# A change to a kernel

A Trainium2 kernel in raw Bass. Each change is traced through the code before it is run; then its result is given, and at the end why.

## The kernel

This version passes the check below. Parts that the changes do not touch are left out, as marked.

~~~python
from contextlib import ExitStack
import numpy as np
import concourse.bass as bass
from concourse import mybir
F32 = mybir.dt.float32
F32R = mybir.dt.float32r
BF16 = mybir.dt.bfloat16
U32 = mybir.dt.uint32
ALU = mybir.AluOpType
ACT = mybir.ActivationFunctionType
AX_X = mybir.AxisListType.X
P = 128
B, S, C = 4, 1024, 128
H, D = 16, 8
J, G = 4, 4
ROWS = P // J
TB = S // P
TT = B * TB
QB = 64
NBLK = S // QB
WIN = 64
PAD = WIN // 2
EXT_A = S + 2 * PAD
KEYS_A = 2 * QB
SPAN_A = P + 2 * PAD
NG = 8
KEYS_B = QB + NG
EXT_B = NBLK * KEYS_B
SPAN_B = 2 * KEYS_B
GLOBALS = [int(v) for v in np.linspace(0, S - 1, NG).astype(np.int64)]
E, F = 8, 512
FC = F // P
SCALE = float(D) ** -0.5
EPS = 1e-5
MASKED = -1e30
def constants():
# ... lines 37 to 52 left out
        own = same & (chan // D % G == g)
# ... lines 54 to 57 left out
    cols = np.zeros((P, 2), np.float32)
    cols[:, 1] = np.arange(P) % ROWS == 3 * D
    heads = np.zeros((P, H), np.float32)
    heads[np.arange(P), 4 * ((np.arange(P) // D) % G) + np.arange(P) // ROWS] = 1
    stack = np.zeros((P, G), np.float32)
    stack[np.arange(P), (np.arange(P) // D) % G] = 1
    sums = np.broadcast_to(np.repeat(np.eye(G), D, axis=1).reshape(1, G * ROWS), (P, G * ROWS))
    experts = np.tile(np.arange(E, dtype=np.float32), (P, 1))
    table = np.concatenate([np.eye(P, dtype=np.float32), cols, heads, stack, experts, sums], axis=1)
    return masks.astype(np.float32), picks.reshape(P, -1).astype(np.float32), np.ascontiguousarray(table.astype(np.float32))
class Token:
    def __init__(self, sem_name, amount):
        self.sem_name, self.amount, self.waited, self.value = sem_name, amount, False, None
class Queues:
    ENGINES = ("sync", "tensor", "vector", "scalar", "gpsimd")
    def __init__(self):
        self.steps = {e: [] for e in self.ENGINES}
    def add(self, engine, stage, after, amount, instruction, *operands, **options):
        token = Token(f"{engine}_{stage}", amount)
        self.steps[engine].append((instruction, operands, options, after, token))
        return token
    def play(self, nc, ctx, block):
        for steps in self.steps.values():
            for _, _, _, after, _ in steps:
                for token in after:
                    if token is not None:
                        token.waited = True
        sems, count = {}, {}
        for engine in self.ENGINES:
            for *_, token in self.steps[engine]:
                if token.waited:
                    name = token.sem_name
                    if name not in sems:
                        sems[name] = ctx.enter_context(nc.semaphore(name))
                    count[name] = count.get(name, 0) + token.amount
                    token.value = count[name]
        def run(engine):
            def body(eng):
                reached = {}
                for instruction, operands, options, after, token in self.steps[engine]:
                    for t in after:
                        if t is not None and reached.get(t.sem_name, 0) < t.value:
                            eng.wait_ge(sems[t.sem_name], t.value)
                            reached[t.sem_name] = t.value
                    ins = instruction(*operands, **options)
                    if token.waited:
                        ins.then_inc(sems[token.sem_name], token.amount)
            return body
        block.sync(run("sync"))
        block.tensor(run("tensor"))
        block.vector(run("vector"))
        block.scalar(run("scalar"))
        block.gpsimd(run("gpsimd"))
def build(nc, x_in, w_a, bo_a, w_b, b_b, b_cols_in, gate_w, w1, w2, masks_in, picks_in, table_in, out):
    Q = Queues()
    def pe(stage, after, instruction, *operands, **options):
        return Q.add("tensor", stage, after, 1, instruction, *operands, **options)
    def dve(stage, after, instruction, *operands, **options):
        return Q.add("vector", stage, after, 1, instruction, *operands, **options)
    def act(stage, after, instruction, *operands, **options):
        return Q.add("scalar", stage, after, 1, instruction, *operands, **options)
    def pool(stage, after, instruction, *operands, **options):
        return Q.add("gpsimd", stage, after, 1, instruction, *operands, **options)
    n_dma = [0]
    def dma(name, dst, src, *after):
        n_dma[0] += 1
        return Q.add("sync", f"{name}_{n_dma[0]}", after, 16, nc.sync.dma_start, dst, src)
    with ExitStack() as ctx:
        def sb(name, shape, dt=F32):
            return ctx.enter_context(nc.sbuf_tensor(name, shape, dt))
        x = sb("x", [P, TT, C])
        xn = sb("xn", [P, TB, C])
        ext = sb("ext", [P, EXT_B])
        kst = sb("kst", [P, G, EXT_B], F32R)
        qst = sb("qst", [P, G, S], F32R)
        hi = sb("hi", [P, 2, 512], F32R)
        lo = sb("lo", [P, 2, 512], F32R)
        picks = sb("picks", [P, 2, 2, G, P], F32R)
        kpl = sb("kpl", [P, S])
        v = sb("v", [P, NBLK, C])
        pt = sb("pt", [P, 2, J, G * P])
        rden = sb("rden", [P, 2, P])
        on = sb("on", [P, 2, G * P])
        mx = sb("mx", [P, J, G, TB])
        mxT = sb("mxT", [P, P], F32R)
# ... lines 143 to 145 left out
        b_cols = sb("b_cols", [P, 2])
        gate = sb("gate", [P, E])
        w1_sb = sb("w1_sb", [P, E, F])
        w2_sb = sb("w2_sb", [P, E, FC, C])
        masks = sb("masks", [P, SPAN_A + KEYS_A + SPAN_B + TB * KEYS_B + P], BF16)
        table = sb("table", [P, P + 2 + H + G + E + G * ROWS])
        power = sb("power", [P, TB])
        stats = sb("stats", [P, TB, 6])
        mv = sb("mv", [P, TB, 2])
        veps = sb("veps", [P, TB])
        rstd = sb("rstd", [P, TB])
        gq = sb("gq", [P, NG])
        gbd = sb("gbd", [P, H, NG])
        gp = sb("gp", [P, S])
        gs = sb("gs", [P, 4])
        gpT = sb("gpT", [QB, NBLK, P])
        gsel = sb("gsel", [P, H, NG])
        gout = sb("gout", [P, NG])
        xnT = sb("xnT", [P, S])
        hT = sb("hT", [P, 2, FC, 512])
        logits = sb("logits", [P, TB, E])
        top = sb("top", [P, TB, 8])
        topi = sb("topi", [P, TB, 8], U32)
        topf = sb("topf", [P, TB, 2])
        wdif = sb("wdif", [P, TB, 1])
        wexp = sb("wexp", [P, TB, 1])
        wsum = sb("wsum", [P, TB, 1])
        wtop = sb("wtop", [P, 2, TB, 1])
        hot = sb("hot", [P, 2, TB, E])
        cw = sb("cw", [P, TB, E])
        bank = [ctx.enter_context(nc.psum_tensor(f"bank{i}", [P, 512], F32)) for i in range(8)]
        freed = [[] for _ in range(8)]
        at = 0
# ... lines 179 to 183 left out
        eye = table[:, 0:P]
        no_bias, one_row = table[:, P:P + 1], table[:, P + 1:P + 2]
        at = P + 2
        table_ap = []
        for n in (H, G, E, G * ROWS):
            table_ap.append(table[:, at:at + n])
            at += n
        head_of, stack_of, iota_e, stack_sums = table_ap
        stack_sums = stack_sums.rearrange("p (g c) -> p g c", g=G)
        x_dram = x_in.rearrange("b (t p) c -> b p t c", p=P)
        out_dram = out.rearrange("b (t p) c -> b p t c", p=P)
        got_x = [dma("x", x[:, b * TB:(b + 1) * TB, :], x_dram[b]) for b in range(1)]
        got_table = dma("table", table[:], table_in)
# ... lines 197 to 204 left out
        got_gate = dma("gate", gate[:], gate_w)
        got_w1 = dma("w1", w1_sb[:], w1.rearrange("e c f -> c e f"))
        got_w2 = dma("w2", w2_sb[:], w2.rearrange("e (k f) c -> f e k c", f=P))
        got_w.append(dma("wb", w_attn[1][:], w_b.rearrange("m c e -> c m e")))
        got_bo.append(dma("bo", b_nat[:, 1, :], b_b[3:4, :].broadcast_to([P, C])))
        got_bias = dma("bv", b_nat[:, 2, :], b_b[2:3, :].broadcast_to([P, C]))
        got_cols = dma("bcols", b_cols[:], b_cols_in)
        power_set = dve("power", [], nc.vector.memset,
            power[:], -0.5)
        got_masks = dve("masks", [masks_landed], nc.vector.tensor_copy, masks[:], staged)
        got_picks = act("picks", [picks_landed], nc.scalar.copy,
            picks[:].rearrange("p m h g n -> p (m h g n)"), staged_picks)
        out_set = []
        for l in range(2):
            for g in range(G):
                last = pool("wout", [got_w[l], got_table], nc.gpsimd.tensor_scalar,
                    w_out[l][:, g, :], w_attn[l][:, 3, :], stack_of[:, g:g + 1], None, ALU.mult)
            out_set.append(last)
        x_ready = [[got_x[b]] for b in range(B)]
        def layer_norm(b):
            tiles = range(TB)
            for t in tiles:
                st = dve("bn", [*x_ready[b]], nc.vector.bn_stats,
                    stats[:, t, :], x[:, b * TB + t, :])
            for t in tiles:
                ag = dve("agg", [st], nc.vector.bn_aggr,
                    mv[:, t, :], stats[:, t, :])
            ve = dve("veps", [ag, *rstd_read], nc.vector.tensor_scalar,
                veps[:], mv[:, :, 1], EPS, None, ALU.add)
            rs = pool("rstd", [ve, power_set], nc.gpsimd.tensor_tensor,
                rstd[:], veps[:], power[:], ALU.pow)
            done = []
            for t in tiles:
                done.append(dve("norm", [rs, *xn_read], nc.vector.tensor_scalar,
                    xn[:, t, :], x[:, b * TB + t, :], mv[:, t, 0:1], rstd[:, t:t + 1], ALU.subtract, ALU.mult))
            rstd_read[:] = [done[-1]]
            return done
        rstd_read, xn_read = [], []
        def transposed(normed, dst_of, *dst_free):
            copies = []
            for c in range(TB // 4):
                bk = 6 + c % 2
                for t in range(4 * c, 4 * c + 4):
                    tr = pe("xT", [normed[t], got_table, *freed[bk]], nc.tensor.transpose,
                        bank[bk][:, (t % 4) * P:(t % 4 + 1) * P], xn[:, t, :], eye)
                copies.append(act("xT", [tr, *dst_free], nc.scalar.copy,
                    dst_of(c), bank[bk][:].rearrange("p (n q) -> p n q", q=QB)))
                freed[bk] = [copies[-1]]
            xn_read[:] = [tr]
            return copies
        last_use = {"ext": [], "kst": [], "qst": [], "v": [], "on": [[], []], "mxT": [], "xnT": [], "pt": [[got_masks], [got_picks]],
                    "rden": [[], []], "hT": [[], []], "kpl": [], "hi": [[], []]}
        def attention(l, b):
            keys, ext_n, span = ((KEYS_A, EXT_A, SPAN_A), (KEYS_B, EXT_B, SPAN_B))[l]
            step = (QB, KEYS_B)[l]
            normed = layer_norm(b)
            if l == 0:
                body = lambda c: ext[:, PAD + 512 * c:PAD + 512 * c + 512].rearrange("p (n q) -> p n q", q=QB)
            else:
                body = lambda c: ext[:, 0:EXT_B].rearrange("p (n k) -> p n k", k=KEYS_B)[:, 8 * c:8 * c + 8, 0:QB]
# ... lines 265 to 280 left out
            chunks += [(1, at, min(512, ext_n - at), ext[:, at:min(at + 512, ext_n)]) for at in range(0, ext_n, 512)]
            def plain(i):
                m, at, n, view = chunks[i]
                bk, r = 4 + i % 2, i % 2
# ... lines 285 to 293 left out
                return ld
            def spread(i, split):
                m, at, n, _ = chunks[i]
                r, dst = i % 2, (qst, kst)[m]
# ... lines 298 to 340 left out
            for t in range(TB):
                for gp2 in range(G // 2):
# ... lines 343 to 364 left out
            neg = dve("neg", [tr, *last_use["mxT"]], nc.vector.tensor_scalar,
                mxT[:], bank[7][:, 0:P], -1.0, None, ALU.mult)
            freed[7] = [neg]
            rows = [dma("mrow", qst[j * ROWS + 3 * D:j * ROWS + 3 * D + 1, :, :].rearrange("o g s -> o (g s)")
                        .rearrange("o (r q) -> o r q", q=P).bitcast(F32), mxT[32 * j:32 * j + 32, :].bitcast(F32),
                        neg, mm)
                    for j in range(J)]
            last_use["mxT"] = rows
            biased = pool("bo", [*normed, got_bo[l]], nc.gpsimd.tensor_tensor,
                          x[:, b * TB:(b + 1) * TB, :], x[:, b * TB:(b + 1) * TB, :],
                          b_nat[:, l:l + 1, :].broadcast_to([P, TB, C]), ALU.add)
            def numerators(t):
                r2 = t % 2
                mask = mask_ap["a_exp"] if l == 0 else mask_ap["b_exp"][:, t * KEYS_B:(t + 1) * KEYS_B]
# ... lines 379 to 400 left out
                return exps
            def values(t, exps):
                r2 = t % 2
                nb, db = 4 + 2 * r2, 5 + 2 * r2
                num, den = bank[nb], bank[db]
                for j in range(J):
                    c = slice(j * ROWS, (j + 1) * ROWS)
                    for g in range(G):
                        mm = pe("den", [exps[j], got_table, *freed[db]], nc.tensor.matmul,
                                den[c, 0:P], stack_sums[0:keys, g, :], pt[0:keys, r2, j, g * P:(g + 1) * P],
                                start=g == 0, stop=g == G - 1, skip_group_check=True, tile_position=(0, c.start))
                rc = dve("rden", [mm], nc.vector.reciprocal, rden[:, r2, :], den[:, 0:P])
                freed[db] = [rc]
                for h in range(2):
                    for j in range(J):
                        c = slice(j * ROWS, (j + 1) * ROWS)
                        pcol = pt[0:keys, r2, j, :].rearrange("p (g b q) -> p g b q", g=G, b=2)[:, :, h, :]
                        ncol = num[c, :].rearrange("p (g b q) -> p g b q", g=G, b=2)[:, :, h, :]
                        mm = pe("pv", [v_set, *freed[nb]], nc.tensor.matmul,
                                ncol, v[0:keys, 2 * t + h, c], pcol, start=h == 0, stop=h == 1,
                                skip_group_check=True, tile_position=(0, c.start))
                last_use["pt"][r2] = [mm]
                on_set = dve("on", [mm, rc, *last_use["on"][r2]], nc.vector.tensor_tensor,
                             on[:, r2, :].rearrange("p (g q) -> p g q", g=G),
                             num[:].rearrange("p (g q) -> p g q", g=G),
                             rden[:, r2:r2 + 1, :].broadcast_to([P, G, P]), ALU.mult)
                freed[nb] = [on_set]
                for i, pos in enumerate(GLOBALS if l else []):
                    if pos // P == t:
                        on_set = dve("gput", [on_set, *g_done], nc.vector.tensor_copy,
                                     on[:, r2, :].rearrange("p (g q) -> p g q", g=G)[:, :, pos % P],
                                     gout[:, i:i + 1].broadcast_to([P, G]))
                return mm, on_set
            def output(t, on_set):
                r2 = t % 2
                nb = 4 + 2 * r2
                for g in range(G):
                    wo = pe("wo", [on_set, out_set[l]], nc.tensor.matmul,
                            bank[nb][:, 0:C], on[:, r2, g * P:(g + 1) * P], w_out[l][:, g, :], start=g == 0,
                            stop=g == G - 1)
                last_use["on"][r2] = [wo]
                rs = dve("resid", [wo, biased], nc.vector.tensor_tensor,
                         x[:, b * TB + t, :], x[:, b * TB + t, :], bank[nb][:, 0:C], ALU.add)
                freed[nb] = [rs]
                return rs
# ... lines 446 to 455 left out
        def global_queries(b, ext_full, v_set):
            for c in range(S // 512):
                bk = 4 + c % 2
                src = ext[:, 0:EXT_B].rearrange("p (n k) -> p n k", k=KEYS_B)[:, 8 * c:8 * c + 8, 0:QB]
                mm = pe("gk", [*freed[bk]], nc.tensor.matmul,
                    bank[bk][:], w_attn[1][:, 1, :], src, start=True, stop=True)
                kp = act("gk", [mm, got_cols], nc.scalar.activation,
                    kpl[:, 512 * c:512 * c + 512], bank[bk][:], ACT.Identity, bias=b_cols[:, 1:2])
                freed[bk] = [kp]
            mm = pe("gq", [*freed[6]], nc.tensor.matmul,
                bank[6][:, 0:NG], w_attn[1][:, 0, :], ext[:, QB:KEYS_B], start=True, stop=True)
            gqd = dve("gq", [mm, got_cols], nc.vector.tensor_scalar,
# ... lines 468 to 473 left out
            for c in range(2):
                mm = pe("gs", [bd, kp, *freed[c]], nc.tensor.matmul,
                    bank[c][:], gbd2, kpl[:, 512 * c:512 * c + 512], start=True, stop=True)
                g1 = dve("gmax", [mm], nc.vector.reduce_max,
                    gs[:, c:c + 1], bank[c][:], AX_X)
            g2 = dve("gmax", [g1], nc.vector.tensor_tensor,
                gs[:, 2:3], gs[:, 0:1], gs[:, 1:2], ALU.max)
# ... lines 481 to 495 left out
                    tr = pe("gT", [g6, *freed[c]], nc.tensor.transpose,
                        bank[c][0:QB, i * P:(i + 1) * P], gp[:, n * QB:(n + 1) * QB], eye)
# ... lines 498 to 506 left out
            freed[6] = [sl]
            return [dve("gout", [sl], nc.vector.reduce_sum,
                gout[:], gsel[:].rearrange("p h n -> p n h"), AX_X)]
        def ffn(b, last):
            normed = layer_norm(b)
            xT = transposed(normed, lambda c: xnT[:, 512 * c:512 * c + 512].rearrange("p (n q) -> p n q", q=QB),
                            *last_use["xnT"])
            for t in range(TB):
                mm = pe("gate", [*xT, got_gate, *freed[7]], nc.tensor.matmul,
                    bank[7][:, t * E:(t + 1) * E], xnT[:, t * P:(t + 1) * P], gate[:], start=t == 0,
                    stop=t == TB - 1, skip_group_check=True)
            lg = dve("gate", [mm], nc.vector.tensor_copy,
                logits[:], bank[7][:, 0:TB * E] .rearrange("p (t n) -> p t n", t=TB))
            freed[7] = [lg]
            for t in range(TB):
                tp = dve("top", [lg], nc.vector.max,
                    top[:, t, :], logits[:, t, :])
            for t in range(TB):
                ti = dve("topi", [tp], nc.vector.max_index,
                    topi[:, t, :], top[:, t, :], logits[:, t, :])
            tf = dve("topf", [ti], nc.vector.tensor_copy,
                topf[:], topi[:, :, 0:2])
            wd = dve("wdif", [ti], nc.vector.tensor_tensor,
                wdif[:], top[:, :, 1:2], top[:, :, 0:1], ALU.subtract)
            we = act("wexp", [wd], nc.scalar.activation,
                wexp[:], wdif[:], ACT.Exp)
            ws = dve("wsum", [we], nc.vector.tensor_scalar,
                wsum[:], wexp[:], 1.0, None, ALU.add)
            wa = dve("wtop", [ws], nc.vector.reciprocal,
                wtop[:, 0], wsum[:])
            wb = dve("wtop", [wa], nc.vector.tensor_tensor,
                wtop[:, 1], wexp[:], wtop[:, 0], ALU.mult)
            iota3 = iota_e.rearrange("p (o n) -> p o n", o=1).broadcast_to([P, TB, E])
            for i in range(2):
                ho = dve("hot", [tf], nc.vector.tensor_tensor,
                    hot[:, i], iota3, topf[:, :, i:i + 1].broadcast_to([P, TB, E]), ALU.is_equal)
            for i in range(2):
                hw = dve("hotw", [ho, wb], nc.vector.tensor_tensor,
                    hot[:, i], hot[:, i], wtop[:, i].broadcast_to([P, TB, E]), ALU.mult)
            cwd = dve("cw", [hw], nc.vector.tensor_tensor,
                cw[:], hot[:, 0], hot[:, 1], ALU.add)
            n = 0
            pending = None
            def second(c, ex, r, gelu):
                bk = 4 + r
                for k in range(FC):
                    for i in range(4):
                        mm = pe("w2", [gelu[k], got_w2, *freed[bk]], nc.tensor.matmul,
                            bank[bk][:, i * C:(i + 1) * C], hT[:, r, k, i * P:(i + 1) * P], w2_sb[:, ex, k, :],
                            start=k == 0 and i == 0, stop=k == FC - 1, skip_group_check=True)
                last_use["hT"][r] = [mm]
                for i in range(4):
                    t = 4 * c + i
                    rs = dve("moe", [mm, cwd, moe_prev.get(t)], nc.vector.scalar_tensor_tensor,
                        out=x[:, b * TB + t, :], in0=bank[bk][:, i * C:(i + 1) * C], scalar=cw[:, t, ex:ex + 1],
                        in1=x[:, b * TB + t, :], op0=ALU.mult, op1=ALU.add)
                    moe_prev[t] = rs
                freed[bk] = [rs]
                return rs
            moe_prev = {}
            for c in range(S // 512):
                for ex in range(E):
                    r = n % 2
                    gelu = []
                    for k in range(FC):
                        bk = k
                        mm = pe("w1", [got_w1, *xT, *freed[bk]], nc.tensor.matmul,
                            bank[bk][:], w1_sb[:, ex, k * P:(k + 1) * P], xnT[:, 512 * c:512 * c + 512],
                            start=True, stop=True)
                        ge = act("gelu", [mm, *last_use["hT"][r]], nc.scalar.activation,
                            hT[:, r, k, :], bank[bk][:], ACT.Gelu)
                        freed[bk] = [ge]
                        gelu.append(ge)
                    if pending:
                        second(*pending)
                    pending = (c, ex, r, gelu)
                    n += 1
            rs = second(*pending)
            last_use["xnT"] = [mm]
            x_ready[b] = [rs]
            if last:
                stores.append(dma("store", out_dram[b], x[:, b * TB:(b + 1) * TB, :], rs))
        stores = []
        for l in range(2):
            for b in range(B):
                attention(l, b)
                ffn(b, l == 1)
        Q.add("sync", "end", stores, 1, nc.sync.drain)
        block = ctx.enter_context(nc.Block())
        Q.play(nc, ctx, block)
def kernel(**inputs):
    import concourse.bacc as bacc
    from concourse.bass_utils import run_bass_kernel_spmd
    a = {k: np.asarray(v) for k, v in inputs.items()}
    def heads(w):
        return w.reshape(*w.shape[:-1], G, J, D).swapaxes(-3, -2).reshape(w.shape)
    masks, picks, table = constants()
    pa, pb = "L0_attn_a_", "L0_attn_b_"
    b_cols = np.stack([heads(a[pb + n]) for n in ("bq", "bk")], axis=1)
# ... lines 606 to 621 left out
    for name, arr in arrays.items():
        arrays[name] = np.ascontiguousarray(arr)
        args.append(nc.dram_tensor(name, arr.shape, mybir.dt.from_np(arr.dtype), kind="ExternalInput").ap())
    args.append(nc.dram_tensor("out", (B, S, C), F32, kind="ExternalOutput").ap())
# ... lines 626 to 628 left out
~~~

## The check

Each version is built for the chip and then run in the instruction-level simulator with its race detector on. The run must end, and the outputs must be finite and agree with the reference within bounds. A version can fail by a data race, a semaphore race, a deadlock, NaN or inf, wrong values, a read of memory that it has not written, or a refusal by the build. The simulator fills memory that was never written with NaN and refuses most reads of bytes that still belong to an earlier tile.

## Change 1, to the kernel above

~~~diff
--- before.py
+++ after.py
@@ -6,6 +6,7 @@
 F32R = mybir.dt.float32r
 BF16 = mybir.dt.bfloat16
 U32 = mybir.dt.uint32
+I32 = mybir.dt.int32
 ALU = mybir.AluOpType
 ACT = mybir.ActivationFunctionType
 AX_X = mybir.AxisListType.X
@@ -30,6 +31,12 @@
 GLOBALS = [int(v) for v in np.linspace(0, S - 1, NG).astype(np.int64)]
 E, F = 8, 512
 FC = F // P
+U = 2
+UT = TT // U
+TOP = 2
+ST = UT * TOP + E - 1
+LOT = 3
+assert ST % LOT == 0
 SCALE = float(D) ** -0.5
 EPS = 1e-5
 MASKED = -1e30
@@ -62,8 +69,11 @@
     stack = np.zeros((P, G), np.float32)
     stack[np.arange(P), (np.arange(P) // D) % G] = 1
     sums = np.broadcast_to(np.repeat(np.eye(G), D, axis=1).reshape(1, G * ROWS), (P, G * ROWS))
+    before = (np.arange(P)[:, None] < np.arange(P)[None, :]).astype(np.float32)
+    slot_tiles = np.tile(np.arange(ST, dtype=np.float32), (P, 1))
     experts = np.tile(np.arange(E, dtype=np.float32), (P, 1))
-    table = np.concatenate([np.eye(P, dtype=np.float32), cols, heads, stack, experts, sums], axis=1)
+    table = np.concatenate([np.eye(P, dtype=np.float32), cols, heads, stack, experts, sums, before, slot_tiles],
+                           axis=1)
     return masks.astype(np.float32), picks.reshape(P, -1).astype(np.float32), np.ascontiguousarray(table.astype(np.float32))
 class Token:
     def __init__(self, sem_name, amount):
@@ -95,10 +105,14 @@
             def body(eng):
                 reached = {}
                 for instruction, operands, options, after, token in self.steps[engine]:
+                    need = {}
                     for t in after:
-                        if t is not None and reached.get(t.sem_name, 0) < t.value:
-                            eng.wait_ge(sems[t.sem_name], t.value)
-                            reached[t.sem_name] = t.value
+                        if t is not None:
+                            need[t.sem_name] = max(need.get(t.sem_name, 0), t.value)
+                    for name, value in need.items():
+                        if reached.get(name, 0) < value:
+                            eng.wait_ge(sems[name], value)
+                            reached[name] = value
                     ins = instruction(*operands, **options)
                     if token.waited:
                         ins.then_inc(sems[token.sem_name], token.amount)
@@ -133,7 +147,6 @@
         hi = sb("hi", [P, 2, 512], F32R)
         lo = sb("lo", [P, 2, 512], F32R)
         picks = sb("picks", [P, 2, 2, G, P], F32R)
-        kpl = sb("kpl", [P, S])
         v = sb("v", [P, NBLK, C])
         pt = sb("pt", [P, 2, J, G * P])
         rden = sb("rden", [P, 2, P])
@@ -148,7 +161,7 @@
         w1_sb = sb("w1_sb", [P, E, F])
         w2_sb = sb("w2_sb", [P, E, FC, C])
         masks = sb("masks", [P, SPAN_A + KEYS_A + SPAN_B + TB * KEYS_B + P], BF16)
-        table = sb("table", [P, P + 2 + H + G + E + G * ROWS])
+        table = sb("table", [P, P + 2 + H + G + E + G * ROWS + P + ST])
         power = sb("power", [P, TB])
         stats = sb("stats", [P, TB, 6])
         mv = sb("mv", [P, TB, 2])
@@ -161,18 +174,39 @@
         gpT = sb("gpT", [QB, NBLK, P])
         gsel = sb("gsel", [P, H, NG])
         gout = sb("gout", [P, NG])
-        xnT = sb("xnT", [P, S])
-        hT = sb("hT", [P, 2, FC, 512])
-        logits = sb("logits", [P, TB, E])
-        top = sb("top", [P, TB, 8])
-        topi = sb("topi", [P, TB, 8], U32)
-        topf = sb("topf", [P, TB, 2])
-        wdif = sb("wdif", [P, TB, 1])
-        wexp = sb("wexp", [P, TB, 1])
-        wsum = sb("wsum", [P, TB, 1])
-        wtop = sb("wtop", [P, 2, TB, 1])
-        hot = sb("hot", [P, 2, TB, E])
-        cw = sb("cw", [P, TB, E])
+        fxn = sb("fxn", [P, UT, C])
+        gT = sb("gT", [P, 2, 512])
+        logits = sb("logits", [P, UT, E])
+        top = sb("top", [P, UT, 8])
+        topi = sb("topi", [P, UT, 8], U32)
+        topf = sb("topf", [P, UT, TOP])
+        wdif = sb("wdif", [P, UT, 1])
+        wexp = sb("wexp", [P, UT, 1])
+        wsum = sb("wsum", [P, UT, 1])
+        wtop = sb("wtop", [P, U, TOP, UT, 1])
+        hot = sb("hot", [P, TOP, UT, E])
+        both = sb("both", [P, UT, E])
+        whole = sb("whole", [P, UT, E])
+        upto = sb("upto", [P, UT, E])
+        rank = sb("rank", [P, UT, E])
+        ones = sb("ones", [P, P])
+        n_int = sb("n_int", [P, 2, E], U32)
+        n_flt = sb("n_flt", [P, 3, E])
+        hit = sb("hit", [P, UT, E])
+        slot_f = sb("slot_f", [P, TOP, UT])
+        slot = sb("slot", [P, U, TOP, UT], U32)
+        passed = sb("passed", [1, ST, E])
+        owner_f = sb("owner_f", [1, 2, ST])
+        owner = sb("owner", [1, U, ST], I32)
+        xs = sb("xs", [P, 2, LOT, C])
+        xsT = sb("xsT", [P, 2, P])
+        w1_own = sb("w1_own", [P, 2, F])
+        w2_own = sb("w2_own", [P, 2, F])
+        hidT = sb("hidT", [P, 2, F])
+        ys = sb("ys", [P, 2, LOT, C])
+        got = sb("got", [P, 4, TOP, C])
+        xs_dram = [nc.dram_tensor(f"xs_dram{u}", (ST * P, C), F32, kind="Internal").ap() for u in range(U)]
+        ys_dram = [nc.dram_tensor(f"ys_dram{u}", (ST * P, C), F32, kind="Internal").ap() for u in range(U)]
         bank = [ctx.enter_context(nc.psum_tensor(f"bank{i}", [P, 512], F32)) for i in range(8)]
         freed = [[] for _ in range(8)]
         at = 0
@@ -185,10 +219,10 @@
         no_bias, one_row = table[:, P:P + 1], table[:, P + 1:P + 2]
         at = P + 2
         table_ap = []
-        for n in (H, G, E, G * ROWS):
+        for n in (H, G, E, G * ROWS, P, ST):
             table_ap.append(table[:, at:at + n])
             at += n
-        head_of, stack_of, iota_e, stack_sums = table_ap
+        head_of, stack_of, iota_e, stack_sums, before, iota_s = table_ap
         stack_sums = stack_sums.rearrange("p (g c) -> p g c", g=G)
         x_dram = x_in.rearrange("b (t p) c -> b p t c", p=P)
         out_dram = out.rearrange("b (t p) c -> b p t c", p=P)
@@ -209,6 +243,14 @@
         got_bo.append(dma("bo", b_nat[:, 1, :], b_b[3:4, :].broadcast_to([P, C])))
         got_bias = dma("bv", b_nat[:, 2, :], b_b[2:3, :].broadcast_to([P, C]))
         got_cols = dma("bcols", b_cols[:], b_cols_in)
+        ones_set = dve("ones", [], nc.vector.memset,
+            ones[:], 1.0)
+        zeros = hidT[:].rearrange("p r f -> p (r f)")
+        zero_src = dve("zero", [], nc.vector.memset, zeros, 0.0)
+        slots_of = [xs_dram[u].rearrange("(p n) c -> p (n c)", p=P) for u in range(U)]
+        zeroed = [[Q.add("sync", f"zeroed{u}", [zero_src], 16, nc.sync.dma_start,
+                         slots_of[u][:, at:min(at + 2 * F, ST * C)], zeros[:, 0:min(2 * F, ST * C - at)])
+                   for at in range(0, ST * C, 2 * F)] for u in range(U)]
         power_set = dve("power", [], nc.vector.memset,
             power[:], -0.5)
         got_masks = dve("masks", [masks_landed], nc.vector.tensor_copy, masks[:], staged)
@@ -221,22 +263,19 @@
                     w_out[l][:, g, :], w_attn[l][:, 3, :], stack_of[:, g:g + 1], None, ALU.mult)
             out_set.append(last)
         x_ready = [[got_x[b]] for b in range(B)]
-        def layer_norm(b):
+        def layer_norm(b, to, to_free):
             tiles = range(TB)
             for t in tiles:
-                st = dve("bn", [*x_ready[b]], nc.vector.bn_stats,
-                    stats[:, t, :], x[:, b * TB + t, :])
+                st = dve("bn", [*x_ready[b]], nc.vector.bn_stats, stats[:, t, :], x[:, b * TB + t, :])
             for t in tiles:
-                ag = dve("agg", [st], nc.vector.bn_aggr,
-                    mv[:, t, :], stats[:, t, :])
-            ve = dve("veps", [ag, *rstd_read], nc.vector.tensor_scalar,
-                veps[:], mv[:, :, 1], EPS, None, ALU.add)
-            rs = pool("rstd", [ve, power_set], nc.gpsimd.tensor_tensor,
-                rstd[:], veps[:], power[:], ALU.pow)
+                ag = dve("agg", [st], nc.vector.bn_aggr, mv[:, t, :], stats[:, t, :])
+            ve = dve("veps", [ag, *rstd_read], nc.vector.tensor_scalar, veps[:], mv[:, :, 1], EPS, None, ALU.add)
+            rs = pool("rstd", [ve, power_set], nc.gpsimd.tensor_tensor, rstd[:], veps[:], power[:], ALU.pow)
             done = []
             for t in tiles:
-                done.append(dve("norm", [rs, *xn_read], nc.vector.tensor_scalar,
-                    xn[:, t, :], x[:, b * TB + t, :], mv[:, t, 0:1], rstd[:, t:t + 1], ALU.subtract, ALU.mult))
+                done.append(dve("norm", [rs, *to_free], nc.vector.tensor_scalar,
+                                to[:, t, :], x[:, b * TB + t, :], mv[:, t, 0:1], rstd[:, t:t + 1], ALU.subtract,
+                                ALU.mult))
             rstd_read[:] = [done[-1]]
             return done
         rstd_read, xn_read = [], []
@@ -253,11 +292,15 @@
             xn_read[:] = [tr]
             return copies
         last_use = {"ext": [], "kst": [], "qst": [], "v": [], "on": [[], []], "mxT": [], "xnT": [], "pt": [[got_masks], [got_picks]],
-                    "rden": [[], []], "hT": [[], []], "kpl": [], "hi": [[], []]}
-        def attention(l, b):
+                    "rden": [[], []], "hT": [[], []], "hi": [[], []],
+                    "fxn": [], "gT": [[], []], "w1_own": [[], []], "w2_own": [[], []], "wexp": [], "slot": [[], []], "owner": [[], []], "xs": [[], []],
+                    "xsT": [[], []], "hidT": [zeroed[0] + zeroed[1]] * 2, "ys": [[], []], "got": [[], [], [], []]}
+        def attention(l, b, in_background=None):
             keys, ext_n, span = ((KEYS_A, EXT_A, SPAN_A), (KEYS_B, EXT_B, SPAN_B))[l]
             step = (QB, KEYS_B)[l]
-            normed = layer_norm(b)
+            normed = layer_norm(b, xn, xn_read)
+            if in_background:
+                in_background()
             if l == 0:
                 body = lambda c: ext[:, PAD + 512 * c:PAD + 512 * c + 512].rearrange("p (n q) -> p n q", q=QB)
             else:
@@ -339,6 +382,9 @@
             g_done = global_queries(b, ext_full, v_set) if l else []
             mask = mask_ap[("a_max", "b_max")[l]]
             for t in range(TB):
+                for _ in range(UT // TB):
+                    if background:
+                        background.pop(0)()
                 for gp2 in range(G // 2):
                     for j in range(J):
                         bk = j + 4 * gp2
@@ -365,9 +411,8 @@
             neg = dve("neg", [tr, *last_use["mxT"]], nc.vector.tensor_scalar,
                 mxT[:], bank[7][:, 0:P], -1.0, None, ALU.mult)
             freed[7] = [neg]
-            rows = [dma("mrow", qst[j * ROWS + 3 * D:j * ROWS + 3 * D + 1, :, :].rearrange("o g s -> o (g s)")
-                        .rearrange("o (r q) -> o r q", q=P).bitcast(F32), mxT[32 * j:32 * j + 32, :].bitcast(F32),
-                        neg, mm)
+            rows = [Q.add("sync", "mrow", [neg, mm], 16, nc.sync.dma_start, qst[j * ROWS + 3 * D:j * ROWS + 3 * D + 1, :, :].rearrange("o g s -> o (g s)")
+                        .rearrange("o (r q) -> o r q", q=P).bitcast(F32), mxT[32 * j:32 * j + 32, :].bitcast(F32))
                     for j in range(J)]
             last_use["mxT"] = rows
             biased = pool("bo", [*normed, got_bo[l]], nc.gpsimd.tensor_tensor,
@@ -460,7 +505,7 @@
                 mm = pe("gk", [*freed[bk]], nc.tensor.matmul,
                     bank[bk][:], w_attn[1][:, 1, :], src, start=True, stop=True)
                 kp = act("gk", [mm, got_cols], nc.scalar.activation,
-                    kpl[:, 512 * c:512 * c + 512], bank[bk][:], ACT.Identity, bias=b_cols[:, 1:2])
+                    gp[:, 512 * c:512 * c + 512], bank[bk][:], ACT.Identity, bias=b_cols[:, 1:2])
                 freed[bk] = [kp]
             mm = pe("gq", [*freed[6]], nc.tensor.matmul,
                 bank[6][:, 0:NG], w_attn[1][:, 0, :], ext[:, QB:KEYS_B], start=True, stop=True)
@@ -473,7 +518,7 @@
             gbd2 = gbd[:].rearrange("p h n -> p (h n)")
             for c in range(2):
                 mm = pe("gs", [bd, kp, *freed[c]], nc.tensor.matmul,
-                    bank[c][:], gbd2, kpl[:, 512 * c:512 * c + 512], start=True, stop=True)
+                    bank[c][:], gbd2, gp[:, 512 * c:512 * c + 512], start=True, stop=True)
                 g1 = dve("gmax", [mm], nc.vector.reduce_max,
                     gs[:, c:c + 1], bank[c][:], AX_X)
             g2 = dve("gmax", [g1], nc.vector.tensor_tensor,
@@ -507,90 +552,206 @@
             freed[6] = [sl]
             return [dve("gout", [sl], nc.vector.reduce_sum,
                 gout[:], gsel[:].rearrange("p h n -> p n h"), AX_X)]
-        def ffn(b, last):
-            normed = layer_norm(b)
-            xT = transposed(normed, lambda c: xnT[:, 512 * c:512 * c + 512].rearrange("p (n q) -> p n q", q=QB),
-                            *last_use["xnT"])
-            for t in range(TB):
-                mm = pe("gate", [*xT, got_gate, *freed[7]], nc.tensor.matmul,
-                    bank[7][:, t * E:(t + 1) * E], xnT[:, t * P:(t + 1) * P], gate[:], start=t == 0,
-                    stop=t == TB - 1, skip_group_check=True)
+        def route(l, u):
+            batches = range(u * B // U, (u + 1) * B // U)
+            normed = []
+            for n, b in enumerate(batches):
+                normed += layer_norm(b, fxn[:, n * TB:(n + 1) * TB, :], last_use["fxn"])
+            for c in range(UT // 4):
+                bk, r = 6 + c % 2, c % 2
+                for t in range(4 * c, 4 * c + 4):
+                    tr = pe("gT", [normed[t], *freed[bk]], nc.tensor.transpose,
+                            bank[bk][:, (t % 4) * P:(t % 4 + 1) * P], fxn[:, t, :], eye)
+                cp = act("gT", [tr, *last_use["gT"][r]], nc.scalar.copy, gT[:, r, :], bank[bk][:])
+                freed[bk] = [cp]
+                for t in range(4 * c, 4 * c + 4):
+                    mm = pe("gate", [cp, got_gate, *freed[5]], nc.tensor.matmul,
+                            bank[5][:, t * E:(t + 1) * E], gT[:, r, (t % 4) * P:(t % 4 + 1) * P], gate[:],
+                            start=t == 0, stop=t == UT - 1, skip_group_check=True)
+                last_use["gT"][r] = [mm]
             lg = dve("gate", [mm], nc.vector.tensor_copy,
-                logits[:], bank[7][:, 0:TB * E] .rearrange("p (t n) -> p t n", t=TB))
-            freed[7] = [lg]
-            for t in range(TB):
-                tp = dve("top", [lg], nc.vector.max,
-                    top[:, t, :], logits[:, t, :])
-            for t in range(TB):
-                ti = dve("topi", [tp], nc.vector.max_index,
-                    topi[:, t, :], top[:, t, :], logits[:, t, :])
-            tf = dve("topf", [ti], nc.vector.tensor_copy,
-                topf[:], topi[:, :, 0:2])
-            wd = dve("wdif", [ti], nc.vector.tensor_tensor,
-                wdif[:], top[:, :, 1:2], top[:, :, 0:1], ALU.subtract)
-            we = act("wexp", [wd], nc.scalar.activation,
-                wexp[:], wdif[:], ACT.Exp)
-            ws = dve("wsum", [we], nc.vector.tensor_scalar,
-                wsum[:], wexp[:], 1.0, None, ALU.add)
-            wa = dve("wtop", [ws], nc.vector.reciprocal,
-                wtop[:, 0], wsum[:])
-            wb = dve("wtop", [wa], nc.vector.tensor_tensor,
-                wtop[:, 1], wexp[:], wtop[:, 0], ALU.mult)
-            iota3 = iota_e.rearrange("p (o n) -> p o n", o=1).broadcast_to([P, TB, E])
-            for i in range(2):
-                ho = dve("hot", [tf], nc.vector.tensor_tensor,
-                    hot[:, i], iota3, topf[:, :, i:i + 1].broadcast_to([P, TB, E]), ALU.is_equal)
-            for i in range(2):
-                hw = dve("hotw", [ho, wb], nc.vector.tensor_tensor,
-                    hot[:, i], hot[:, i], wtop[:, i].broadcast_to([P, TB, E]), ALU.mult)
-            cwd = dve("cw", [hw], nc.vector.tensor_tensor,
-                cw[:], hot[:, 0], hot[:, 1], ALU.add)
-            n = 0
-            pending = None
-            def second(c, ex, r, gelu):
-                bk = 4 + r
+                     logits[:], bank[5][:, 0:UT * E].rearrange("p (t n) -> p t n", t=UT))
+            freed[5] = [lg]
+            for t in range(UT):
+                tp = dve("top", [lg], nc.vector.max, top[:, t, :], logits[:, t, :])
+            for t in range(UT):
+                ti = dve("topi", [tp], nc.vector.max_index, topi[:, t, :], top[:, t, :], logits[:, t, :])
+            tf = dve("topf", [ti], nc.vector.tensor_copy, topf[:], topi[:, :, 0:TOP])
+            wd = dve("wdif", [ti, *last_use["wexp"]], nc.vector.tensor_tensor,
+                     wdif[:], top[:, :, 1:2], top[:, :, 0:1], ALU.subtract)
+            we = act("wexp", [wd], nc.scalar.activation, wexp[:], wdif[:], ACT.Exp)
+            iota3 = iota_e.rearrange("p (o n) -> p o n", o=1).broadcast_to([P, UT, E])
+            for i in range(TOP):
+                ho = dve("hot", [tf, got_table], nc.vector.tensor_tensor,
+                         hot[:, i], iota3, topf[:, :, i:i + 1].broadcast_to([P, UT, E]), ALU.is_equal)
+            bo = dve("both", [ho], nc.vector.tensor_tensor, both[:], hot[:, 0], hot[:, 1], ALU.add)
+            ws = dve("wsum", [we], nc.vector.tensor_scalar, wsum[:], wexp[:], 1.0, None, ALU.add)
+            wa = dve("wtop", [ws], nc.vector.reciprocal, wtop[:, u, 0], wsum[:])
+            wb = dve("wtop", [wa], nc.vector.tensor_tensor, wtop[:, u, 1], wexp[:], wtop[:, u, 0], ALU.mult)
+            last_use["wexp"] = [wb]
+            flat = both[:].rearrange("p t n -> p (t n)")
+            pe("rank", [bo, *freed[4]], nc.tensor.matmul, bank[4][:, 0:UT * E], before, flat, start=True, stop=True)
+            mm = pe("rank", [ones_set, *freed[5]], nc.tensor.matmul,
+                    bank[5][:, 0:UT * E], ones[:], flat, start=True, stop=True)
+            wh = dve("whole", [mm], nc.vector.tensor_copy, whole[:].rearrange("p t n -> p (t n)"), bank[5][:, 0:UT * E])
+            freed[5] = [wh]
+            for n in range(E):
+                up = dve("upto", [wh], nc.vector.tensor_tensor_scan,
+                         upto[:, :, n], ones[:, 0:UT], whole[:, :, n], 0.0, ALU.mult, ALU.add)
+            r1 = dve("rank", [up], nc.vector.tensor_tensor, rank[:], upto[:], whole[:], ALU.subtract)
+            r2 = dve("rank", [r1], nc.vector.tensor_tensor,
+                     rank[:], rank[:], bank[4][:, 0:UT * E].rearrange("p (t n) -> p t n", t=UT), ALU.add)
+            freed[4] = [r2]
+            n1 = dve("tiles", [up], nc.vector.tensor_scalar, n_int[:, 0], upto[:, UT - 1, :], P - 1.0, None, ALU.add)
+            n2 = dve("tiles", [n1], nc.vector.tensor_scalar,
+                     n_int[:, 1], n_int[:, 0], P.bit_length() - 1, None, ALU.logical_shift_right)
+            n3 = dve("tiles", [n2], nc.vector.tensor_copy, n_flt[:, 0], n_int[:, 1])
+            n4 = dve("tiles", [n3], nc.vector.tensor_tensor_scan,
+                     n_flt[:, 1], ones[:, 0:E], n_flt[:, 0], 0.0, ALU.mult, ALU.add)
+            n5 = dve("tiles", [n4], nc.vector.tensor_tensor, n_flt[:, 2], n_flt[:, 1], n_flt[:, 0], ALU.subtract)
+            r3 = dve("rank", [r2, n5], nc.vector.scalar_tensor_tensor,
+                     out=rank[:], in0=n_flt[:, 2:3, :].broadcast_to([P, UT, E]), scalar=float(P), in1=rank[:],
+                     op0=ALU.mult, op1=ALU.add)
+            sl = None
+            for i in range(TOP):
+                hi_ = dve("slot", [r3, sl], nc.vector.tensor_tensor, hit[:], hot[:, i], rank[:], ALU.mult)
+                sl = dve("slot", [hi_], nc.vector.reduce_sum, slot_f[:, i, :], hit[:], AX_X)
+            placed = dve("placed", [sl, *last_use["slot"][u]], nc.vector.tensor_copy, slot[:, u], slot_f[:])
+            o1 = dve("owner", [n4], nc.vector.tensor_tensor,
+                     passed[:], iota_s[0:1, :].rearrange("p (s o) -> p s o", o=1).broadcast_to([1, ST, E]),
+                     n_flt[0:1, 1:2, :].broadcast_to([1, ST, E]), ALU.is_ge)
+            o2 = dve("owner", [o1], nc.vector.reduce_sum, owner_f[:, 0, :], passed[:], AX_X)
+            o3 = dve("owner", [o2], nc.vector.tensor_scalar,
+                     owner_f[:, 1, :], owner_f[:, 0, :], E - 1.0, float(F), ALU.min, ALU.mult)
+            owned = dve("owner", [o3, *last_use["owner"][u]], nc.vector.tensor_copy, owner[:, u, :], owner_f[:, 1, :])
+            routed[u] = (normed, placed, owned)
+            last_use["fxn"] = [mm]
+        def scatter(l, u):
+            normed, placed, _ = routed[u]
+            scattered[u] = []
+            for t in range(UT):
+                for i in range(TOP):
+                    scattered[u].append(Q.add(
+                        "gpsimd", f"scatter{l}{u}", [normed[-1], placed, *zeroed[u], *xs_read[u]], 16,
+                        nc.gpsimd.indirect_dma_start, xs_dram[u],
+                        bass.IndirectOffsetOnAxis(slot[:, u, i, t:t + 1], 0), fxn[:, t, :], None))
+            last_use["fxn"] = scattered[u]
+        def experts(l, u):
+            owned = routed[u][2]
+            xs_tiles = xs_dram[u].rearrange("(n p) c -> p n c", p=P)
+            ys_tiles = ys_dram[u].rearrange("(n p) c -> p n c", p=P)
+            w1_flat = w1_sb[:].rearrange("c e f -> c (e f)")
+            w2_flat = w2_sb[:].rearrange("f e k c -> f (e k c)")
+            loaded, turned, hidden, weights = {}, {}, {}, {}
+            def load(n):
+                loaded[n] = Q.add("sync", f"xs{n % 2}", [*scattered[u], *last_use["xs"][n % 2]], 16,
+                                  nc.sync.dma_start, xs[:, n % 2, :, :], xs_tiles[:, n * LOT:(n + 1) * LOT, :])
+            def turn(n):
+                if n % LOT == 0:
+                    load(n // LOT)
+                lot, r = n // LOT, n % 2
+                tr = pe("xsT", [loaded[lot], *freed[r]], nc.tensor.transpose,
+                        bank[r][:, 0:P], xs[:, lot % 2, n % LOT, :], eye)
+                last_use["xs"][lot % 2] = [tr]
+                turned[n] = act("xsT", [tr, *last_use["xsT"][r]], nc.scalar.copy, xsT[:, r, :], bank[r][:, 0:P])
+                freed[r] = [turned[n]]
+            def fetch_weights(n):
+                r = n % 2
+                def copy(to, table):
+                    offset = nc.vector.value_load(owner[0:1, u, n:n + 1], min_val=0, max_val=(E - 1) * F)
+                    return nc.vector.tensor_copy(to, table[:, bass.DynSlice(offset, F)])
+                weights[n] = [dve("w1_own", [owned, got_w1, *last_use["w1_own"][r]], copy, w1_own[:, r, :], w1_flat),
+                              dve("w2_own", [got_w2, *last_use["w2_own"][r]], copy, w2_own[:, r, :], w2_flat)]
+                last_use["owner"][u] = [weights[n][1]]
+            def first(n):
+                r = n % 2
                 for k in range(FC):
-                    for i in range(4):
-                        mm = pe("w2", [gelu[k], got_w2, *freed[bk]], nc.tensor.matmul,
-                            bank[bk][:, i * C:(i + 1) * C], hT[:, r, k, i * P:(i + 1) * P], w2_sb[:, ex, k, :],
-                            start=k == 0 and i == 0, stop=k == FC - 1, skip_group_check=True)
-                last_use["hT"][r] = [mm]
-                for i in range(4):
-                    t = 4 * c + i
-                    rs = dve("moe", [mm, cwd, moe_prev.get(t)], nc.vector.scalar_tensor_tensor,
-                        out=x[:, b * TB + t, :], in0=bank[bk][:, i * C:(i + 1) * C], scalar=cw[:, t, ex:ex + 1],
-                        in1=x[:, b * TB + t, :], op0=ALU.mult, op1=ALU.add)
-                    moe_prev[t] = rs
-                freed[bk] = [rs]
-                return rs
-            moe_prev = {}
-            for c in range(S // 512):
-                for ex in range(E):
-                    r = n % 2
-                    gelu = []
-                    for k in range(FC):
-                        bk = k
-                        mm = pe("w1", [got_w1, *xT, *freed[bk]], nc.tensor.matmul,
-                            bank[bk][:], w1_sb[:, ex, k * P:(k + 1) * P], xnT[:, 512 * c:512 * c + 512],
-                            start=True, stop=True)
-                        ge = act("gelu", [mm, *last_use["hT"][r]], nc.scalar.activation,
-                            hT[:, r, k, :], bank[bk][:], ACT.Gelu)
-                        freed[bk] = [ge]
-                        gelu.append(ge)
-                    if pending:
-                        second(*pending)
-                    pending = (c, ex, r, gelu)
-                    n += 1
-            rs = second(*pending)
-            last_use["xnT"] = [mm]
-            x_ready[b] = [rs]
-            if last:
-                stores.append(dma("store", out_dram[b], x[:, b * TB:(b + 1) * TB, :], rs))
+                    mm = pe("first", [turned[n], weights[n][0], *freed[2 + r]], nc.tensor.matmul,
+                            bank[2 + r][:, k * P:(k + 1) * P], w1_own[:, r, k * P:(k + 1) * P], xsT[:, r, :],
+                            start=k == 0, stop=k == FC - 1, skip_group_check=True)
+                last_use["w1_own"][r] = [mm]
+                last_use["xsT"][r] = [mm]
+                hidden[n] = act("gelu", [mm, *last_use["hidT"][r]], nc.scalar.activation,
+                                hidT[:, r, :], bank[2 + r][:], ACT.Gelu)
+                freed[2 + r] = [hidden[n]]
+            def second(n):
+                lot, r = n // LOT, n % 2
+                for k in range(FC):
+                    mm = pe("second", [hidden[n], weights[n][1], *freed[4 + r]], nc.tensor.matmul,
+                            bank[4 + r][:, 0:C], hidT[:, r, k * P:(k + 1) * P], w2_own[:, r, k * C:(k + 1) * C],
+                            start=k == 0, stop=k == FC - 1)
+                last_use["w2_own"][r] = [mm]
+                last_use["hidT"][r] = [mm]
+                yd = dve("ys", [mm, *last_use["ys"][lot % 2]], nc.vector.tensor_copy,
+                         ys[:, lot % 2, n % LOT, :], bank[4 + r][:, 0:C])
+                freed[4 + r] = [yd]
+                if n % LOT == LOT - 1:
+                    st = Q.add("sync", f"ys{lot % 2}", [yd, *ys_read[u]], 16, nc.sync.dma_start,
+                               ys_tiles[:, lot * LOT:(lot + 1) * LOT, :], ys[:, lot % 2, :, :])
+                    last_use["ys"][lot % 2] = [st]
+                    stored[u].append(st)
+            stored[u] = []
+            for n in range(ST + 2):
+                if n % 2 == 1 and background:
+                    background.pop(0)()
+                if n < ST:
+                    turn(n)
+                    fetch_weights(n)
+                if 0 <= n - 1 < ST:
+                    first(n - 1)
+                if 0 <= n - 2 < ST:
+                    second(n - 2)
+            xs_read[u] = list(loaded.values())
+        def combine(l, u):
+            fetched = {}
+            def fetch(t):
+                r = t % 4
+                fetched[t] = [Q.add("gpsimd", f"got{r}", [*stored[u], *last_use["got"][r]], 16,
+                                    nc.gpsimd.indirect_dma_start, got[:, r, i, :], None, ys_dram[u],
+                                    bass.IndirectOffsetOnAxis(slot[:, u, i, t:t + 1], 0)) for i in range(TOP)]
+                last_use["slot"][u] = ys_read[u] = fetched[t]
+            def step(t):
+                for ahead in range(t, min(t + 3, UT)) if t == 0 else range(t + 2, min(t + 3, UT)):
+                    fetch(ahead)
+                at, prev = u * UT + t, None
+                for i in range(TOP):
+                    prev = dve("moe", [*fetched[t], prev], nc.vector.scalar_tensor_tensor,
+                               out=x[:, at, :], in0=got[:, t % 4, i, :], scalar=wtop[:, u, i, t],
+                               in1=x[:, at, :], op0=ALU.mult, op1=ALU.add)
+                last_use["got"][t % 4] = [prev]
+                x_ready[at // TB] = [prev]
+                if l == 1 and t % 4 == 3:
+                    b, tb = at // TB, at % TB
+                    stores.append(Q.add("sync", "store", [prev], 16, nc.sync.dma_start,
+                                        out_dram[b][:, tb - 3:tb + 1, :], x[:, at - 3:at + 1, :]))
+            background.extend([lambda t=t: step(t) for t in range(UT)])
+        background = []
+        routed, scattered, stored = {}, {}, {}
+        xs_read, ys_read = {u: [] for u in range(U)}, {u: [] for u in range(U)}
         stores = []
-        for l in range(2):
-            for b in range(B):
-                attention(l, b)
-                ffn(b, l == 1)
+        attention(0, 0)
+        attention(0, 1)
+        route(0, 0)
+        attention(0, 2, lambda: scatter(0, 0))
+        experts(0, 0)
+        combine(0, 0)
+        attention(0, 3)
+        route(0, 1)
+        attention(1, 0, lambda: scatter(0, 1))
+        experts(0, 1)
+        combine(0, 1)
+        attention(1, 1)
+        route(1, 0)
+        attention(1, 2, lambda: scatter(1, 0))
+        attention(1, 3)
+        route(1, 1)
+        scatter(1, 1)
+        experts(1, 0)
+        combine(1, 0)
+        experts(1, 1)
+        combine(1, 1)
+        while background:
+            background.pop(0)()
         Q.add("sync", "end", stores, 1, nc.sync.drain)
         block = ctx.enter_context(nc.Block())
         Q.play(nc, ctx, block)
~~~

### Trace

1. Hunks in order.
- I32 and the constants: TT = 32, U = 2, UT = 16, TOP = 2, ST = 16*2+7 = 39, LOT = 3.
- `table` gains `before` (128 columns) and `slot_tiles` (39).
- `play`: waits of one instruction are merged to the largest value per semaphore.
- Buffers: `kpl`, `xnT`, `hT`, `cw` go. `fxn`, `gT`, the routing tiles, `xs`, `xsT`, `w1_own`, `w2_own`, `hidT`, `ys`, `got` and four DRAM tensors come.
- Setup: `ones`, zero source in `hidT`, DMAs `zeroed0`/`zeroed1`.
- `layer_norm` takes its target; `attention` takes a callback and pops `background`.
- `mrow` DMAs share one semaphore; `global_queries` uses `gp` for `kpl`.
- `ffn` becomes `route` (banks 4 to 7), `scatter`, `experts` (banks 0 to 5) and `combine`, with a new main order.

2. Does SBUF still hold everything? Bytes per partition:
- `x` 16384, `xn` 4096, `ext` 4608, `kst` 18432, `qst` 16384, `hi`+`lo` 8192, `picks` 8192, `v` 8192, `pt` 16384, `rden` 1024, `on` 4096, `mx`+`mxT` 1024: 107008.
- The omitted declarations, if they hold only two `w_attn`, two `w_out` and a three-row `b_nat`, are 9728: 116736.
- `b_cols`+`gate` 40, `w1_sb`+`w2_sb` 32768, `masks` 2336, `table` 453*4 = 1812, norm tiles 352, global tiles 13392: 167436.
- `fxn`+`gT` 12288, routing tiles from `logits` to `owner` 8624: 188348.
- `xs` 3072, `xsT` 1024, `w1_own`+`w2_own`+`hidT` 12288, `ys` 3072, `got` 4096: 211900.
The Trainium skill, on SBUF, gives about 208 KiB usable, 212992 bytes. About 1 KB remains, on an assumption about three unseen lines. A small risk stays.

3. Zeroing. ST*C = 4992, chunks of 1024: four full, the last 896. The source is `hidT`, 1024 wide. Could gelu overwrite the source early? `"hidT": [zeroed[0] + zeroed[1]] * 2` makes the first gelu of each slot wait for all ten. Scatter waits `*zeroed[u]`, merged to 80, the full sum. Closed.

4. `mrow`: four DMAs share a count. `neg` waits `*last_use["mxT"]`, all four, merged to the largest value, before the next group is issued. The consumer in `numerators` is left out; whether it names all rows is unseen.

5. `kpl` in `gp`. The second call's ACT write of `gp` waits `mm` of `gk`, which follows the old `gT` transposes on PE; the skill on TensorE says matmuls complete in program order. The softmax write to `gp` is left out, but its maximum depends on both `gs` matmuls through `g1`, `g2`. Nothing printed is open.

6. `layer_norm` twice in `route`. The second call's `veps` waits `rstd_read`, the first call's last norm, and rewrites `rstd` only afterwards. Target `fxn` waits `last_use["fxn"]`, which is the scatter list after the first unit. Closed.

7. Routing arithmetic. `before[k, m] = k < m` as lhsT gives a strict prefix over tokens; `ones` gives the tile total on all partitions. `upto - whole` is the earlier tiles' count. `(count + 127) >> 7` rounds up, shift 128.bit_length()-1 = 7. At most 32 + 7 = 39 tiles fill ST exactly. `owner` counts inclusive sums passed, is capped at 7, times 512: offsets 0 to 3584, and 3584+512 = 4096 fits both flattened tables. The first rank matmul has no waiter, but `r2` follows `wh`, whose `mm` is later on PE. Correct values here.

8. `combine`. Step 0 fetches 0, 1, 2; step 1 fetches 3; step 4 fetches 6 into `got[2]`, whose last user, step 2, is recorded. `ys_read[u] = fetched[t]` keeps only tile 15, but each moe op waited on its own fetch and the later `yd` is behind them on DVE. Background pops are 2 per t, 16 per attention, and the final `while background` loop pops what is left, so the list empties. Closed.

9. `experts`, pipeline by hand. Each trip runs `turn(n)`, `fetch_weights(n)`, `first(n - 1)`, `second(n - 2)`.
- n=0: `w1_own[0]`, `w2_own[0]` filled.
- n=1: slot 1 filled; `first(0)` issued, recording `last_use["w1_own"][0]` and `["xsT"][0]`.
- n=2: `turn(2)` waits `first(0)` for `xsT[0]`; good. The `w1_own[0]` copy waits `first(0)`; good. The `w2_own[0]` copy is `dve("w2_own", [got_w2, *last_use["w2_own"][r]], copy, w2_own[:, r, :], w2_flat)`.

10. What is in `last_use["w2_own"][0]` at n=2? It is written only by `last_use["w2_own"][r] = [mm]` inside `second`, and `second(0)` is called after `fetch_weights(2)` in the same trip. The list is empty in the first experts call. `second(0)` reads `w2_own[:, 0, ...]` and waits for `weights[0][1]`, the old fill, only.

11. Is there another order? The DVE copy for tile 2 sits behind the `w1_own` copy, which waits on `first(0)`. `second(0)` is on PE behind `turn(2)`, `first(1)` and the wait for `hidden[0]`, the gelu that itself follows `first(0)`. So DVE may write as soon as `first(0)` ends, while PE has not begun `second(0)`. `yd` of tile 0, which does wait for `second(0)`, stands after the copy on DVE and holds nothing back. `first(1)` waits `weights[1][0]`, not tile 2's copy. Neither direction is ordered: a write against a read of `w2_own[:, 0, :]`.

12. Middle trip, n=20: the copy waits `second(16)` from trip 18, while `second(18)` is still to be issued and reads the same slot. Last fill, n=38: it waits `second(34)`, with `second(36)` pending. Every trip from 2 on has the fault; three live tiles share two slots. Where tiles n-2 and n have different owners the values would be wrong too.

13. Neighbours. `hidT[r]` at `first(n-1)` waits `second(n-3)`, issued the trip before: fine. `xs` lot 2 waits lot 0's last transpose: fine. `value_load` of `owner` follows the wait on `owned`: fine. Banks 0/1, 2/3, 4/5 each wait `freed`.

14. Weighing. The `w2_own` overwrite is present on every schedule from the third tile of the first experts call, and no wait covers it. The space margin and the unseen `mrow` consumer are only possibilities. A race detector should report the unordered accesses before final values are compared. Forecast: a data race on `w2_own`.

Verdict before the run: it fails with a data race (chance of passing: 4 in 100).

### Result

The version failed with a data race.

~~~text
RaceCondition: Single-core race (core 0)
WRITE(w2_own) without proper synchronization with prior op WRITE(w2_own) which is DVE instruction #516, but this WRITE is only synchronized with DVE instructions through #515.
Prior Instruction I-11368 : DVE TensorCopy out=[dt.float32@w2_own_set:[[1024, 128], [1, 512]]] in=[dt.float32@w2_sb_set:R[DVE_tmp_11371][[4096, 128], [1, 512]]]  update:S[vector_w2_own]++1
Current Instruction I-11425 : DVE TensorCopy out=[dt.float32@w2_own_set:[[1024, 128], [1, 512]]] in=[dt.float32@w2_sb_set:R[DVE_tmp_11428][[4096, 128], [1, 512]]]  update:S[vector_w2_own]++1
  Fi
~~~

## Trying a fix

Steps 10 and 11 found this fault. The message pairs prior write I-11368, DVE #516, with current write I-11425 of `w2_own`. The latter is covered only through #515, likely the `w1_own` fill that `first(0)` awaited. The refill must follow `second(n - 2)`; its text is cut.

~~~diff
--- before.py
+++ after.py
@@ -697,9 +697,10 @@
                 if n < ST:
                     turn(n)
-                    fetch_weights(n)
                 if 0 <= n - 1 < ST:
                     first(n - 1)
                 if 0 <= n - 2 < ST:
                     second(n - 2)
+                if n < ST:
+                    fetch_weights(n)
             xs_read[u] = list(loaded.values())
         def combine(l, u):
~~~

The refill now waits for `second(n - 2)`, which awaited the old fill, so both the overwrite of a live tile and the write pair are ordered. `first(n - 1)` uses weights fetched one trip earlier, and `yd` before the fill depends only on older work, so no cycle of waits appears. No space is added. The unseen consumer of `mrow` and the detector's view of the indirect DMAs on `xs_dram` remain the main risks. Chance of passing: 85 in 100.

The patched version passed the check.

The run confirms that moving `fetch_weights(n)` behind `second(n - 2)` removes the reported race and shows no second fault; the patched version was not run on a chip. The patch cures the fault but orders more than needed: the `w1_own` fill now also stands behind `yd` of tile n-2 on DVE, so its overlap with `second(n - 2)` is given up. By the code, moving the `w2_own` fill alone would do.

## Why change 1 failed

The deciding rule comes from the code: the refill of a slot must be ordered after the last reader of that slot, and `last_use` names that reader only once its call has been made. Before the change no weight fill needed this. The two-slot `hT` did and kept it, since `second` of tile n-2 was called one trip before the gelus that refilled its slot. `ffn` read `w1_sb` and `w2_sb` directly, each loaded once behind `got_w1` and `got_w2`, and had no weight slots to refill.

A chip could be harmed too (not run): engines synchronise only through semaphores, by the Trainium skill, so DVE may overwrite the weights before or during the read in `second(0)`. If it does, values go wrong where the two tiles' owners differ.

The trace in hindsight. The forecast was right. Steps 10 and 11 decided it, and they hold. Step 11 followed the missing wait to a write against a read; the message reports write against write, the same missing wait. Recounting the 39 tiles, the 80 increments and the waits at n=20 and n=38 agrees with the code.

Step 2 rested on assumed shapes of unprinted declarations, and steps 4 and 5 on left-out lines. The failing version reached the simulator, which settles the space doubt. The patched version leaves the `mrow` and `gp` lines unchanged and passed, so the check found no fault there; the chip stays unproven.

To carry over. When a pipelined loop refills a two-slot buffer, check at trip n that the refill's waits cover the reader of tile n-2, directly or through work ordered after it. A fetch issued ahead of that reader's call takes an older or empty record from `last_use`.
